# A change to a kernel

A Trainium2 kernel in raw Bass. Each change is traced through the code before it is run; then its result is given, and at the end why.

## The inputs

The reference program's inputs, by name, type and shape:

~~~text
L0_attn_x: float32 [16, 512, 256]
L0_attn_time_mix_k: float32 [1, 1, 256]
L0_attn_time_mix_v: float32 [1, 1, 256]
L0_attn_time_mix_r: float32 [1, 1, 256]
L0_attn_time_decay: float32 [16, 16]
L0_attn_time_first: float32 [16, 16]
L0_attn_Wk: float32 [256, 256]
L0_attn_Wv: float32 [256, 256]
L0_attn_Wr: float32 [256, 256]
L0_attn_Wo: float32 [256, 256]
L0_attn_ln_g: float32 [256]
L0_attn_ln_b: float32 [256]
L0_ffn_gate_weight: float32 [8, 256]
L0_ffn_w_gate: float32 [8, 128, 256]
L0_ffn_w_up: float32 [8, 128, 256]
L0_ffn_w_down: float32 [8, 256, 128]
L0_ffn_ws_gate: float32 [256, 256]
L0_ffn_ws_up: float32 [256, 256]
L0_ffn_ws_down: float32 [256, 256]
~~~

## The kernel

This version passes the check below.

~~~python
from contextlib import ExitStack
import concourse.bass as bass
from concourse import mybir
F32 = mybir.dt.float32
F16 = mybir.dt.float16
U32 = mybir.dt.uint32
ALU = mybir.AluOpType
ACT = mybir.ActivationFunctionType
P = 128
EPS = 1e-5
TOPK = 2
ROUTE_SCALE = 2.5
W_SCALE = 256.0
W_UNSCALE = 1.0 / W_SCALE
STEPS = 20
HALF = STEPS // 2
def upto(s, per=1, part=0):
    i, off = s
    return i * per + (off * per + part + 1)
def residuals(phase, s, n_seq):
    i, off = s
    if phase == "A":
        return 2 if isinstance(i, int) and i + off == 0 else i * 4 + off * 4
    return min(4 * (i + off) + 6, 4 * n_seq) if isinstance(i, int) else i * 4 + (off * 4 + 6)
def step_tables(n_chunks, n_shared):
    pe_mid = {0: [("r_proj", -1)], 2: [("scan_turn", -1)], 4: [("turn", -1, "o2")],
              5: [("out_proj", -1)], 7: [("turn", -1, "3")], 8: [("router", -1, "B")],
              10: [("router_turn", -1, "B"), ("turn", 1, "1")], 12: [("router", 1, "A")],
              16: [("router_turn", 1, "A")]}
    pe_post = {13: [("turn", 0, "2")], 17: [("kv_proj", 0, 0)], 18: [("kv_proj", 0, 1)]}
    act_pre = {18: [("k_copy", 0, 0)], 19: [("k_copy", 0, 1)]}
    act_post = {0: [("r_copy", -1, 0), ("r_copy", -1, 1)],
                2: [("o_copy", -1, 0), ("o_copy", -1, 1)],
                4: [("o_affine", -1, 0), ("o_affine", -1, 1), ("o_hi", -1, 0), ("o_hi", -1, 1)],
                7: [("x_hi", -1, "3", 0), ("x_hi", -1, "3", 1)],
                10: [("router_turned", -1, "B"), ("x_hi", 1, "1", 0), ("x_hi", 1, "1", 1)],
                13: [("mix_in", 0, 0), ("mix_in", 0, 1)],
                15: [("mix_hi", 0, 0), ("mix_hi", 0, 1)],
                16: [("router_turned", 1, "A"), ("mix_hi", 0, 2), ("mix_hi", 0, 3)],
                18: [("mix_hi", 0, 4), ("mix_hi", 0, 5)]}
    dve_pre = {0: [("scan", -1, 1)], 1: [("receptance", -1)],
               3: [("stats", -1, "o")], 5: [("o_lo", -1, 0), ("o_lo", -1, 1)],
               6: [("stats", -1, "3")], 8: [("x_lo", -1, "3", 0), ("x_lo", -1, "3", 1)],
               11: [("x_lo", 1, "1", 0), ("x_lo", 1, "1", 1)],
               12: [("stats", 0, "2")], 13: [("norm", 0, "2")], 14: [("shift_diff", 0)],
               15: [("mix", 0, 0), ("mix", 0, 1)], 16: [("mix", 0, 2), ("mix", 0, 3)],
               17: [("mix_lo", 0, 2), ("mix_lo", 0, 3)],
               18: [("kv", 0, 0), ("mix", 0, 4), ("mix", 0, 5)],
               19: [("kv", 0, 1), ("mix_lo", 0, 4), ("mix_lo", 0, 5)]}
    dve_post = {0: [("bonus", -1, 0), ("bonus", -1, 1)], 1: [("residual", -2, "B")],
                3: [("norm", -1, "o")], 4: [("stats", 1, "1")], 5: [("out_residual", -1)],
                6: [("norm", -1, "3")], 7: [("norm", 1, "1")],
                8: [("top2", -1, "B")], 9: [("combine", -1, "B")], 11: [("residual", 0, "A")], 12: [("top2", 1, "A")],
                14: [("combine", 1, "A")],
                16: [("mix_lo", 0, 0), ("mix_lo", 0, 1)],
                19: [("scan", 0, 0)]}
    tables = {e: [] for e in ("pe", "act", "dve", "pool", "sp")}
    for k in range(STEPS):
        f, c = ("A", k) if k < HALF else ("B", k - HALF)
        seq = 0 if f == "A" else -1
        back = {n: (("A", k - n, 0) if k - n < HALF else ("B", k - n - HALF, -1)) if k >= n
                else ("B", HALF + k - n, -2) for n in (1, 2)}
        pe = [("gate_up", seq, f, c)]
        pe += pe_mid.get(k, []) + [("down", back[2][2], back[2][0], back[2][1])] + pe_post.get(k, [])
        tables["pe"].append(pe)
        last = (back[1][2], back[1][0], back[1][1])
        tables["act"].append([("hidden_hi", *last)] + act_pre.get(k, []) + [("silu", seq, f, c)]
                             + act_post.get(k, []))
        weigh = [("weigh", seq, f, c)] if c >= n_shared else []
        tables["dve"].append([("hidden_lo", *last)] + dve_pre.get(k, []) + [("gated", seq, f, c)]
                             + weigh + dve_post.get(k, []))
        tables["pool"].append({3: [("rstd", -1, "o")], 4: [("rstd", 1, "1")], 6: [("rstd", -1, "3")],
                               8: [("route_exp", -1, "B")], 12: [("rstd", 0, "2"),
                               ("route_exp", 1, "A")]}.get(k, []))
        tables["sp"].append({1: [("load_norm", 1), ("store", -2)],
                             10: [("spread", -1, "B")], 11: [("load", 1)],
                              16: [("spread", 1, "A")]}.get(k, []))
    return tables
def program(nc, x, w_chunks, w_attn, w_router, channels, comb_dram, out):
    NSEQ, T, C = x.shape
    NCH = w_chunks.shape[0]
    KC = C // P
    NT = T // P
    NE = w_router.shape[2]
    NSH = NCH - NE
    GU = 2 * KC * P
    assert NCH == HALF and T == 512 and C == 256
    MIX_K, MIX_V, MIX_R, DECAY, FIRST, LN_G, LN_B = range(7)
    WAHEAD = 3
    HBUF = 5
    assert NCH % HBUF == 0 and NCH % 2 == 0
    PHASE = {"1": "A", "3": "B"}
    tables = step_tables(NCH, NSH)
    KINDS = {"gate_up": "chunk", "silu": "chunk", "gated": "chunk",
             "weigh": "chunk", "hidden_hi": "hidden", "hidden_lo": "hidden", "down": "down",
             "residual": "residual"}
    START, STOP, LAST = 1, NSEQ - 2, NSEQ - 1
    def kind(what, off):
        return KINDS.get(what, "prep" if off == 1 else "chain")
    ALL = ("chunk", "hidden", "down", "residual", "prep", "chain")
    FFN = ("chunk", "hidden", "down")
    REST = ("residual", "prep", "chain")
    prologue = [(-1, k, ALL) for k in range(STEPS)] + [(0, k, ALL) for k in range(HALF)]
    prologue += [(0, k, ("prep",)) for k in (10, 11, 12)]
    prologue += [(0, 10, ("hidden",)), (1, 0, ("chunk",)), (0, 10, ("down", "chain"))]
    prologue += [(0, k, ("prep",)) for k in (13, 14)]
    prologue += [(1, 1, FFN), (0, 11, ("down", "residual", "chain"))]
    prologue += [(0, k, ("prep",)) for k in range(15, STEPS)]
    chain = [(0, k, ("residual", "chain")) for k in range(12, STEPS)]
    chain += [(1, k, REST) for k in range(HALF)]
    for c in range(2, HALF):
        prologue.append((1, c, FFN))
        prologue += chain[len(chain) * (c - 2) // (HALF - 2):len(chain) * (c - 1) // (HALF - 2)]
    epilogue = [(STOP, k, ALL) for k in range(HALF, STEPS)] + [(LAST, k, ALL) for k in range(HALF)]
    chain = [(LAST, k, REST) for k in range(HALF, STEPS)]
    chain += [(LAST + 1, k, REST if k != 1 else ("prep", "chain")) for k in range(7)]
    for c in range(HALF):
        epilogue.append((LAST, HALF + c, FFN))
        epilogue += chain[len(chain) * c // HALF:len(chain) * (c + 1) // HALF]
    epilogue += [(LAST + 1, k, REST) for k in range(7, HALF)]
    epilogue += [(LAST + 1, 0, ("hidden",)), (LAST + 1, 10, ALL), (LAST + 1, 0, ("down",)),
                 (LAST + 1, 11, ALL), (LAST + 1, 1, ("down", "residual"))]
    epilogue += [(LAST + 1, k, ALL) for k in range(12, STEPS)]
    epilogue += [(LAST + 2, k, ALL) for k in range(2)]
    loop = [(0, k) for k in range(HALF, STEPS)] + [(1, k) for k in range(HALF)]
    def live(i, off):
        return not isinstance(i, int) or 0 <= i + off < NSEQ
    def walk(eng, table, do):
        def steps(some):
            for i, k, kinds in some:
                for what, off, *args in table[k]:
                    if live(i, off) and kind(what, off) in kinds:
                        do[what]((i, off), *args)
        steps(prologue)
        with eng.Fori(START, STOP) as i:
            for later, k in loop:
                for what, off, *args in table[k]:
                    do[what]((i, off + later), *args)
        steps(epilogue)
    def whole_stream(table):
        order = prologue + [(i + later, k, ALL) for i in range(START, STOP) for later, k in loop]
        for i, k, kinds in order + epilogue:
            for what, off, *args in table[k]:
                if live(i, off) and kind(what, off) in kinds:
                    yield what, i + off, args
    OUT_BANK, RING = 0, (2, 3, 4, 5, 6, 7)
    USES = {"gate_up": 2, "turn": 2, "scan_turn": 2, "out_proj": 2, "kv_proj": 2, "r_proj": 2,
            "router": 1, "router_turn": 1}
    PASSED = {"router_turn": 2}
    banks, before, held = {}, {}, {}
    n_ring = 0
    for what, seq, args in whole_stream(tables["pe"]):
        for b in range(USES.get(what, 0)):
            bank = RING[n_ring % len(RING)]
            n_ring += 1
            banks[what, *args, b, seq] = bank
            if bank in held:
                t, s = held[bank]
                before[what, *args, b, seq] = (t, s - seq)
            held[bank] = ((what, *args, b), seq)
        n_ring += PASSED.get(what, 0)
    IN_LOOP = NSEQ // 2
    assert all(banks[t] == banks[*t[:-1], IN_LOOP + 1] and before[t] == before[*t[:-1], IN_LOOP + 1]
               for t in banks if t[-1] == IN_LOOP)
    def at(s):
        i, off = s
        return i + off if isinstance(i, int) else IN_LOOP
    def bank_of(s, *task_b):
        return banks[*task_b, at(s)]
    with ExitStack() as ctx:
        def sb(name, shape, dt=F32):
            return ctx.enter_context(nc.sbuf_tensor(name, shape, dt))
        def sem(name):
            return ctx.enter_context(nc.semaphore(name))
        ps = ctx.enter_context(nc.psum_tensor("ps", [P, 8, 512], F32))
        w_hi = sb("w_hi", [P, NCH, GU + C], F16)
        w_lo = sb("w_lo", [P, NCH, GU + C], F16)
        a_hi = sb("a_hi", [P, 4, KC, C], F16)
        a_lo = sb("a_lo", [P, 4, KC, C], F16)
        r_hi = sb("r_hi", [P, KC, NE], F16)
        r_lo = sb("r_lo", [P, KC, NE], F16)
        r_stage = sb("r_stage", [P, KC, NE])
        chan = sb("chan", [P, 7, KC])
        decay = sb("decay", [P, KC])
        arena = sb("arena", [P, NCH * (GU + C) + 4 * KC * C])
        w_stage = arena[:, 0:NCH * (GU + C)].rearrange("p (c n) -> p c n", c=NCH)
        a_stage = arena[:, NCH * (GU + C):].rearrange("p (a k n) -> p a k n", a=4, k=KC)
        mix32 = arena[:, 0:6 * T].rearrange("p (j t) -> p j t", j=6)
        def tile_at(n):
            return arena[:, (6 + 2 * n) * T:(8 + 2 * n) * T].rearrange("p (m t) -> p m t", m=KC)
        diff, k_sb, kv_sb, state, r_sb, o_aff = (tile_at(n) for n in range(6))
        ident = sb("ident", [P, P])
        experts = sb("experts", [P, NT, TOPK, NE])
        neg_half = sb("neg_half", [P, NT])
        inv_e = sb("inv_e", [P, NT, TOPK])
        euler = sb("euler", [P, KC])
        eps_t = sb("eps_t", [P, NT])
        x0 = sb("x0", [P, NT, C])
        x_norm = sb("x_norm", [P, NT, C])
        x1 = sb("x1", [P, NT, C])
        x2 = sb("x2", [P, NT, C])
        x3 = sb("x3", [P, NT, C])
        o_tok = sb("o_tok", [P, NT, C])
        LNS = ("1", "2", "o", "3")
        normed = {n: sb(f"normed{n}", [P, NT, C]) for n in ("1", "2", "3")} | {"o": o_tok}
        ln_in = {"1": x_norm, "2": x1, "o": o_tok}
        stat = {n: sb(f"stat{n}", [P, NT, 6]) for n in LNS}
        mean_var = {n: sb(f"mean_var{n}", [P, NT, 2]) for n in LNS}
        var_eps = {n: sb(f"var_eps{n}", [P, NT]) for n in LNS}
        rstd_t = {n: sb(f"rstd{n}", [P, NT]) for n in LNS}
        xh = {f: sb(f"xh{f}", [P, KC, T], F16) for f in "AB"}
        xl = {f: sb(f"xl{f}", [P, KC, T], F16) for f in "AB"}
        shifted = sb("shifted", [P, KC, T + 1])
        mix_h = sb("mix_h", [P, 6, T], F16)
        mix_l = sb("mix_l", [P, 6, T], F16)
        oh = sb("oh", [P, KC, T], F16)
        ol = sb("ol", [P, KC, T], F16)
        silu_t = sb("silu_t", [P, 2, T])
        gated_t = sb("gated_t", [P, 2, T])
        hid = sb("hid", [P, 2, T])
        hid_h = sb("hid_h", [P, HBUF, T], F16)
        hid_l = sb("hid_l", [P, HBUF, T], F16)
        logits = {f: sb(f"logits{f}", [P, NT, NE]) for f in "AB"}
        best = {f: sb(f"best{f}", [P, NT, NE]) for f in "AB"}
        best_at = {f: sb(f"best_at{f}", [P, NT, NE], U32) for f in "AB"}
        p_exp = {f: sb(f"p_exp{f}", [P, NT, TOPK]) for f in "AB"}
        p_one = sb("p_one", [P, NT, TOPK])
        score = sb("score", [P, NT, TOPK])
        score_sum = sb("score_sum", [P, NT])
        score_eps = sb("score_eps", [P, NT])
        score_inv = sb("score_inv", [P, NT])
        share = sb("share", [P, NT, TOPK])
        chosen = sb("chosen", [P, NT, TOPK, NE])
        chosen_w = sb("chosen_w", [P, NT, TOPK, NE])
        comb = sb("comb", [P, NT, NE])
        comb_t = {f: sb(f"comb_t{f}", [NE, T]) for f in "AB"}
        AT_ONCE = 2
        spread_t = {f: sb(f"spread_t{f}", [P, NE, T]) for f in "AB"}
        w_in = [sem(f"w_in{c}") for c in range(NCH)]
        attn_in, router_in, chan_in = sem("attn_in"), sem("router_in"), sem("chan_in")
        x_in, x_norm_in, stored = sem("x_in"), sem("x_norm_in"), sem("stored")
        w_hi_done, w_split = sem("w_hi_done"), sem("w_split")
        const_set, consts = sem("const_set"), sem("consts")
        gate_done = {f: sem(f"gate_done{f}") for f in "AB"}
        up_done = {f: sem(f"up_done{f}") for f in "AB"}
        down_done = {f: sem(f"down_done{f}") for f in "AB"}
        comb_out = {f: sem(f"comb_out{f}") for f in "AB"}
        spread_in = {f: [sem(f"spread_in{f}{q}") for q in range(NE // AT_ONCE)] for f in "AB"}
        silu_done = {f: sem(f"silu_done{f}") for f in "AB"}
        gated_done = {f: sem(f"gated_done{f}") for f in "AB"}
        weigh_done = {f: sem(f"weigh_done{f}") for f in "AB"}
        hi_done = {f: sem(f"hi_done{f}") for f in "AB"}
        lo_done = {f: sem(f"lo_done{f}") for f in "AB"}
        residual_done, x2_done = sem("residual_done"), sem("x2_done")
        stats_done = {n: sem(f"stats_done{n}") for n in LNS}
        moments_done = {n: sem(f"moments_done{n}") for n in LNS}
        var_done = {n: sem(f"var_done{n}") for n in LNS}
        rstd_done = {n: sem(f"rstd_done{n}") for n in LNS}
        norm_done = {n: sem(f"norm_done{n}") for n in LNS}
        turned = {n: sem(f"turned{n}") for n in ("1", "2", "o2", "3")}
        turned_hi = {n: sem(f"turned_hi{n}") for n in ("1", "3")}
        turned_lo = {n: sem(f"turned_lo{n}") for n in ("1", "3")}
        mix_in_done, diff_done = sem("mix_in_done"), sem("diff_done")
        mix_done, mix_hi_done, mix_lo_done = sem("mix_done"), sem("mix_hi_done"), sem("mix_lo_done")
        k_done, v_done, r_done = sem("k_done"), sem("v_done"), sem("r_done")
        k_copied, r_copied = sem("k_copied"), sem("r_copied")
        kv_done, scan_done, bonus_done = sem("kv_done"), sem("scan_done"), sem("bonus_done")
        mixed_done, scan_turned, o_copied = sem("mixed_done"), sem("scan_turned"), sem("o_copied")
        o_affine_done, o_hi_done, o_lo_done = sem("o_affine_done"), sem("o_hi_done"), sem("o_lo_done")
        out_proj_done = sem("out_proj_done")
        router_done = {f: sem(f"router_done{f}") for f in "AB"}
        logits_out = {f: sem(f"logits_out{f}") for f in "AB"}
        max_done = {f: sem(f"max_done{f}") for f in "AB"}
        top2_done = {f: sem(f"top2_done{f}") for f in "AB"}
        exp_done = {f: sem(f"exp_done{f}") for f in "AB"}
        comb_step = {f: sem(f"comb_step{f}") for f in "AB"}
        comb_done = {f: sem(f"comb_done{f}") for f in "AB"}
        comb_turned = {f: sem(f"comb_turned{f}") for f in "AB"}
        comb_copied = {f: sem(f"comb_copied{f}") for f in "AB"}
        def x2_of(s):
            return x_norm if at(s) == LAST else x2
        def own_wait(eng, signal, value):
            eng.wait_ge(consts, 2)
            eng.wait_ge(signal, value)
        def silu_before(s, f, c):
            i, off = s
            if c >= 2:
                return s, f, c - 2
            prev, other = ((i, off - 2), "B") if f == "A" else ((i, off + 1), "A")
            if live(i, prev[1]):
                return prev, other, c + NCH - 2
            return ((i, off - 1), f, c + NCH - 2) if live(i, off - 1) else (None, f, c)
        def released(task, s):
            what, *args, b = task
            if what == "gate_up":
                f, c = args
                return (silu_done, gated_done)[b][f], upto(s, NCH, c)
            if what == "turn":
                n = args[0]
                if n == "2":
                    return mix_in_done, upto(s, KC, b)
                if n == "o2":
                    return o_affine_done, upto(s, KC, b)
                return turned_lo[n], upto(s, KC, b)
            if what == "scan_turn":
                return o_copied, upto(s, 2, b)
            if what == "out_proj":
                return x2_done, upto(s, 2, b)
            if what == "kv_proj":
                return (k_copied, kv_done)[b], upto(s, KC, args[0])
            if what == "r_proj":
                return r_copied, upto(s, KC, b)
            if what == "router":
                return logits_out[args[0]], upto(s)
            return comb_copied[args[0]], upto(s)
        block = ctx.enter_context(nc.Block())
        @block.sync
        def _(sp):
            x_tok = x.rearrange("s (j p) c -> s p j c", p=P)
            out_tok = out.rearrange("s (j p) c -> s p j c", p=P)
            def load_next(s):
                i, off = s
                if isinstance(i, int) and i + off == 0:
                    return
                sp.wait_ge(residual_done, residuals("A", (i, off - 1), NSEQ))
                sp.dma_start(x0[:], x_tok[i + off]).then_inc(x_in, 16)
            def store(s):
                i, off = s
                sp.wait_ge(residual_done, residuals("B", s, NSEQ))
                sp.dma_start(out_tok[i + off], x3[:]).then_inc(stored, 16)
            def load_norm(s):
                i, off = s
                if isinstance(i, int) and i + off == 0:
                    return
                sp.wait_ge(norm_done["1"], i + off)
                sp.dma_start(x_norm[:], x_tok[i + off]).then_inc(x_norm_in, 16)
            def spread(s, f):
                sp.wait_ge(comb_copied[f], upto(s))
                sp.dma_start(comb_dram[f], comb_t[f][:]).then_inc(comb_out[f], 16)
                sp.wait_ge(comb_out[f], upto(s, 16, 15))
                for q in range(NE // AT_ONCE):
                    some = slice(q * AT_ONCE, (q + 1) * AT_ONCE)
                    sp.dma_start(spread_t[f][:, some, :], comb_dram[f][some, :].partition_broadcast(P))\
                        .then_inc(spread_in[f][q], 16)
            sp.dma_start(x_norm[:], x_tok[0]).then_inc(x_norm_in, 16)
            sp.dma_start(r_stage[:], w_router).then_inc(router_in, 16)
            for c in range(0, NCH):
                sp.dma_start(w_stage[:, c, :], w_chunks[c]).then_inc(w_in[c], 16)
            sp.dma_start(x0[:], x_tok[0]).then_inc(x_in, 16)
            sp.dma_start(a_stage, w_attn).then_inc(attn_in, 16)
            walk(sp, tables["sp"], {"load": load_next, "load_norm": load_norm, "store": store,
                                    "spread": spread})
            sp.wait_ge(stored, 16 * NSEQ)
        @block.gpsimd
        def _(pool):
            g = nc.gpsimd
            g.memset(ident[:], 0.0).then_inc(const_set, 1)
            g.memset(neg_half[:], -0.5).then_inc(const_set, 1)
            g.memset(inv_e[:], 0.36787944117144233).then_inc(const_set, 1)
            g.memset(euler[:], 2.718281828459045).then_inc(const_set, 1)
            g.memset(shifted[:, :, 0:1], 0.0).then_inc(const_set, 1)
            g.memset(eps_t[:], EPS).then_inc(const_set, 1)
            pool.wait_ge(const_set, 6)
            g.affine_select(out=ident[:], in_=ident[:], compare_op=ALU.not_equal, fill=1.0, base=0,
                            pattern=[[-1, P]], channel_multiplier=1).then_inc(consts, 1)
            pool.wait_ge(chan_in, 16)
            g.tensor_tensor(decay[:], euler[:], chan[:, DECAY, :], ALU.pow).then_inc(consts, 1)
            def rstd(s, n):
                pool.wait_ge(moments_done[n], upto(s))
                g.tensor_tensor(var_eps[n][:], mean_var[n][:, :, 1], eps_t[:], ALU.add)\
                    .then_inc(var_done[n], 1)
                pool.wait_ge(var_done[n], upto(s))
                g.tensor_tensor(rstd_t[n][:], var_eps[n][:], neg_half[:], ALU.pow)\
                    .then_inc(rstd_done[n], 1)
            def route_exp(s, f):
                pool.wait_ge(top2_done[f], upto(s))
                g.tensor_tensor(p_exp[f][:], inv_e[:], best[f][:, :, 0:TOPK], ALU.pow)\
                    .then_inc(exp_done[f], 1)
            walk(pool, tables["pool"], {"rstd": rstd, "route_exp": route_exp})
        @block.tensor
        def _(pe):
            def bank_free(s, *task_b):
                if (*task_b, at(s)) in before:
                    task, rel = before[(*task_b, at(s))]
                    pe.wait_ge(*released(task, (s[0], s[1] + rel)))
                return bank_of(s, *task_b)
            def three(out_ap, hi_w, lo_w, hi_x, lo_x, first, last, lone):
                nc.tensor.matmul(out_ap, hi_w, hi_x, start=first, stop=False, skip_group_check=lone)
                nc.tensor.matmul(out_ap, lo_w, hi_x, start=False, stop=False, skip_group_check=lone)
                return nc.tensor.matmul(out_ap, hi_w, lo_x, start=False, stop=last,
                                        skip_group_check=lone)
            def gate_up(s, f, c):
                i, off = s
                if c == 0:
                    pe.wait_ge(turned_lo["1" if f == "A" else "3"], upto(s, KC, KC - 1))
                if f == "A" and isinstance(i, int) and i + off == 0:
                    pe.wait_ge(w_split, c + 2)
                for b, done in ((0, gate_done), (1, up_done)):
                    bank = bank_free(s, "gate_up", f, c, b)
                    for k in range(KC):
                        cols = slice(k * 2 * P + b * P, k * 2 * P + (b + 1) * P)
                        mm = three(ps[:, bank, :], w_hi[:, c, cols], w_lo[:, c, cols],
                                   xh[f][:, k, :], xl[f][:, k, :], k == 0, k == KC - 1, False)
                    mm.then_inc(done[f], 1)
            def down(s, f, c):
                i, off = s
                pe.wait_ge(lo_done[f], upto(s, NCH, c))
                if c == 0 and not (f == "A" and isinstance(i, int) and i + off == 0):
                    if f == "A":
                        pe.wait_ge(residual_done, i * 4 + (off * 4 - 2))
                    else:
                        v = i * 4 + (off * 4 + 4)
                        pe.wait_ge(residual_done, min(v, 4 * NSEQ - 2) if isinstance(i, int) else v)
                b = c % HBUF
                for j in range(NT):
                    tok = slice(j * P, (j + 1) * P)
                    half = ps[:, OUT_BANK + j // 2, (j % 2) * C:(j % 2 + 1) * C]
                    wh, wl = w_hi[:, c, GU:], w_lo[:, c, GU:]
                    nc.tensor.matmul(half, hid_h[:, b, tok], wh, start=(c == 0 and j % 2 == 0),
                                     stop=False, skip_group_check=True)
                    nc.tensor.matmul(half, hid_h[:, b, tok], wl, start=False, stop=False,
                                     skip_group_check=True)
                    mm = nc.tensor.matmul(half, hid_l[:, b, tok], wh, start=False,
                                          stop=(c == NCH - 1 and j % 2 == 1), skip_group_check=True)
                mm.then_inc(down_done[f], 1)
            def turn(s, n):
                pe.wait_ge(norm_done[n[0]], upto(s))
                for m in range(KC):
                    bank = bank_free(s, "turn", n, m)
                    for j in range(NT):
                        mm = nc.tensor.transpose(ps[:, bank, j * P:(j + 1) * P],
                                                 normed[n[0]][:, j, m * P:(m + 1) * P], ident[:])
                    mm.then_inc(turned[n], 1)
            def kv_proj(s, m):
                if m == 0:
                    pe.wait_ge(mix_lo_done, upto(s, 6, 3))
                    first_attn(s)
                for b, done in ((0, k_done), (1, v_done)):
                    bank = bank_free(s, "kv_proj", m, b)
                    project(bank, b, m).then_inc(done, 1)
            def project(bank, which, m):
                for k in range(KC):
                    cols = slice(m * P, (m + 1) * P)
                    mm = three(ps[:, bank, :], a_hi[:, which, k, cols], a_lo[:, which, k, cols],
                               mix_h[:, which * KC + k, :], mix_l[:, which * KC + k, :],
                               k == 0, k == KC - 1, False)
                return mm
            def first_attn(s):
                if isinstance(s[0], int) and sum(s) == 0:
                    pe.wait_ge(w_split, NCH + 2)
            def r_proj(s):
                pe.wait_ge(mix_lo_done, upto(s, 6, 5))
                for m in range(KC):
                    bank = bank_free(s, "r_proj", m)
                    project(bank, 2, m).then_inc(r_done, 1)
            def scan_turn(s):
                pe.wait_ge(mixed_done, upto(s))
                for b in range(2):
                    bank = bank_free(s, "scan_turn", b)
                    for j in range(2):
                        for m in range(KC):
                            t0 = (2 * b + j) * P
                            mm = nc.tensor.transpose(ps[:, bank, j * C + m * P:j * C + (m + 1) * P],
                                                     state[:, m, t0:t0 + P], ident[:])
                    mm.then_inc(scan_turned, 1)
            def out_proj(s):
                pe.wait_ge(o_lo_done, upto(s, KC, KC - 1))
                for b in range(2):
                    bank = bank_free(s, "out_proj", b)
                    for j in range(2):
                        tok = slice((2 * b + j) * P, (2 * b + j + 1) * P)
                        half = ps[:, bank, j * C:(j + 1) * C]
                        for k in range(KC):
                            nc.tensor.matmul(half, oh[:, k, tok], a_hi[:, 3, k, :],
                                             start=(k == 0 and j == 0), stop=False,
                                             skip_group_check=True)
                            nc.tensor.matmul(half, oh[:, k, tok], a_lo[:, 3, k, :], start=False,
                                             stop=False, skip_group_check=True)
                            mm = nc.tensor.matmul(half, ol[:, k, tok], a_hi[:, 3, k, :], start=False,
                                                  stop=(k == KC - 1 and j == 1),
                                                  skip_group_check=True)
                    mm.then_inc(out_proj_done, 1)
            def router(s, f):
                pe.wait_ge(turned_lo["1" if f == "A" else "3"], upto(s, KC, KC - 1))
                if f == "A" and isinstance(s[0], int) and sum(s) == 0:
                    pe.wait_ge(w_split, 1)
                bank = bank_free(s, "router", f, 0)
                for j in range(NT):
                    tok = slice(j * P, (j + 1) * P)
                    cell = ps[:, bank, j * NE:(j + 1) * NE]
                    for k in range(KC):
                        nc.tensor.matmul(cell, xh[f][:, k, tok], r_hi[:, k, :],
                                         start=(j == 0 and k == 0), stop=False, skip_group_check=True)
                        nc.tensor.matmul(cell, xh[f][:, k, tok], r_lo[:, k, :], start=False,
                                         stop=False, skip_group_check=True)
                        mm = nc.tensor.matmul(cell, xl[f][:, k, tok], r_hi[:, k, :], start=False,
                                              stop=(j == NT - 1 and k == KC - 1),
                                              skip_group_check=True)
                mm.then_inc(router_done[f], 1)
            def router_turn(s, f):
                pe.wait_ge(comb_done[f], upto(s))
                bank = bank_free(s, "router_turn", f, 0)
                for j in range(NT):
                    mm = nc.tensor.transpose(ps[0:NE, bank, j * P:(j + 1) * P], comb[:, j, :],
                                             ident[:])
                mm.then_inc(comb_turned[f], 1)
            pe.wait_ge(consts, 1)
            walk(pe, tables["pe"], {
                "gate_up": gate_up, "down": down, "turn": turn,
                "kv_proj": kv_proj, "r_proj": r_proj, "scan_turn": scan_turn, "out_proj": out_proj,
                "router": router, "router_turn": router_turn})
        @block.scalar
        def _(act):
            act.dma_start(chan[:], channels).then_inc(chan_in, 16)
            def split_weights(c):
                if c < 0:
                    act.wait_ge(router_in, 16)
                    nc.scalar.activation(r_hi[:], r_stage[:], ACT.Copy, scale=W_SCALE)\
                        .then_inc(w_hi_done, 1)
                elif c < NCH:
                    act.wait_ge(w_in[c], 16)
                    nc.scalar.activation(w_hi[:, c, :], w_stage[:, c, :], ACT.Copy, scale=W_SCALE)\
                        .then_inc(w_hi_done, 1)
                else:
                    act.wait_ge(attn_in, 16)
                    nc.scalar.activation(a_hi[:], a_stage, ACT.Copy, scale=W_SCALE)\
                        .then_inc(w_hi_done, 1)
            def silu(s, f, c):
                if f == "A" and isinstance(s[0], int) and sum(s) == 0:
                    if c + WAHEAD <= NCH:
                        split_weights(c + WAHEAD)
                act.wait_ge(gate_done[f], upto(s, NCH, c))
                last, lf, lc = silu_before(s, f, c)
                if last is not None:
                    act.wait_ge(gated_done[lf], upto(last, NCH, lc))
                nc.scalar.activation(silu_t[:, c % 2, :], ps[:, bank_of(s, "gate_up", f, c, 0), :],
                                     ACT.Silu, scale=W_UNSCALE).then_inc(silu_done[f], 1)
            def hidden_hi(s, f, c):
                if c < NSH:
                    act.wait_ge(gated_done[f], upto(s, NCH, c))
                else:
                    act.wait_ge(weigh_done[f], upto(s, NE, c - NSH))
                b = c % HBUF
                nc.scalar.copy(hid_h[:, b, :], hid[:, c % 2, :]).then_inc(hi_done[f], 1)
            def x_hi(s, n, m):
                act.wait_ge(turned[n], upto(s, KC, m))
                nc.scalar.copy(xh[PHASE[n]][:, m, :], ps[:, bank_of(s, "turn", n, m), :])\
                    .then_inc(turned_hi[n], 1)
            def mix_in(s, m):
                act.wait_ge(turned["2"], upto(s, KC, m))
                nc.scalar.copy(shifted[:, m, 1:T + 1], ps[:, bank_of(s, "turn", "2", m), :])\
                    .then_inc(mix_in_done, 1)
            def mix_hi(s, j):
                act.wait_ge(mix_done, upto(s, 6, j))
                nc.scalar.copy(mix_h[:, j, :], mix32[:, j, :]).then_inc(mix_hi_done, 1)
            def k_copy(s, m):
                act.wait_ge(k_done, upto(s, KC, m))
                nc.scalar.activation(k_sb[:, m, :], ps[:, bank_of(s, "kv_proj", m, 0), :], ACT.Copy,
                                     scale=W_UNSCALE).then_inc(k_copied, 1)
            def r_copy(s, m):
                act.wait_ge(r_done, upto(s, KC, m))
                nc.scalar.activation(r_sb[:, m, :], ps[:, bank_of(s, "r_proj", m), :], ACT.Copy,
                                     scale=W_UNSCALE).then_inc(r_copied, 1)
            def o_copy(s, b):
                act.wait_ge(scan_turned, upto(s, 2, b))
                nc.scalar.copy(o_tok[:, 2 * b:2 * b + 2, :],
                               ps[:, bank_of(s, "scan_turn", b), :].rearrange("p (j c) -> p j c", j=2))\
                    .then_inc(o_copied, 1)
            def o_affine(s, m):
                act.wait_ge(turned["o2"], upto(s, KC, m))
                nc.scalar.activation(o_aff[:, m, :], ps[:, bank_of(s, "turn", "o2", m), :], ACT.Identity,
                                     bias=chan[:, LN_B, m:m + 1], scale=chan[:, LN_G, m:m + 1])\
                    .then_inc(o_affine_done, 1)
            def o_hi(s, m):
                act.wait_ge(o_affine_done, upto(s, KC, m))
                nc.scalar.copy(oh[:, m, :], o_aff[:, m, :]).then_inc(o_hi_done, 1)
            def router_turned(s, f):
                act.wait_ge(comb_turned[f], upto(s))
                nc.scalar.copy(comb_t[f][:], ps[0:NE, bank_of(s, "router_turn", f, 0), :])\
                    .then_inc(comb_copied[f], 1)
            act.wait_ge(consts, 1)
            nc.scalar.activation(silu_t[:, 1, 0:1], ident[:, 0:1], ACT.Silu)
            for c in range(-1, WAHEAD):
                split_weights(c)
            act.wait_ge(chan_in, 16)
            walk(act, tables["act"], {
                "silu": silu, "hidden_hi": hidden_hi, "x_hi": x_hi, "mix_in": mix_in,
                "mix_hi": mix_hi, "k_copy": k_copy, "r_copy": r_copy, "o_copy": o_copy,
                "o_affine": o_affine, "o_hi": o_hi, "router_turned": router_turned})
        @block.vector
        def _(dve):
            v = nc.vector
            def split_weights(c):
                dve.wait_ge(w_hi_done, c + 2)
                if c < 0:
                    hi, lo, full = r_hi[:], r_lo[:], r_stage[:]
                elif c < NCH:
                    hi, lo, full = w_hi[:, c, :], w_lo[:, c, :], w_stage[:, c, :]
                else:
                    flat = "p a k n -> p (a k n)"
                    hi, lo, full = (a_hi[:].rearrange(flat), a_lo[:].rearrange(flat),
                                    a_stage.rearrange(flat))
                v.scalar_tensor_tensor(out=lo, in0=full, scalar=W_SCALE, in1=hi, op0=ALU.mult,
                                       op1=ALU.subtract).then_inc(w_split, 1)
            def gated(s, f, c):
                if f == "A" and isinstance(s[0], int) and sum(s) == 0:
                    if c + WAHEAD <= NCH:
                        split_weights(c + WAHEAD)
                dve.wait_ge(silu_done[f], upto(s, NCH, c))
                dve.wait_ge(up_done[f], upto(s, NCH, c))
                to = hid if c < NSH else gated_t
                v.scalar_tensor_tensor(out=to[:, c % 2, :], in0=ps[:, bank_of(s, "gate_up", f, c, 1), :],
                                       scalar=W_UNSCALE, in1=silu_t[:, c % 2, :], op0=ALU.mult,
                                       op1=ALU.mult).then_inc(gated_done[f], 1)
            def weigh(s, f, c):
                dve.wait_ge(gated_done[f], upto(s, NCH, c))
                dve.wait_ge(spread_in[f][(c - NSH) // AT_ONCE], upto(s, 16, 15))
                v.tensor_tensor(hid[:, c % 2, :], gated_t[:, c % 2, :],
                                spread_t[f][:, c - NSH, :], ALU.mult)\
                    .then_inc(weigh_done[f], 1)
            def hidden_lo(s, f, c):
                dve.wait_ge(hi_done[f], upto(s, NCH, c))
                b = c % HBUF
                v.tensor_tensor(hid_l[:, b, :], hid[:, c % 2, :], hid_h[:, b, :], ALU.subtract)\
                    .then_inc(lo_done[f], 1)
            def residual(s, f):
                i, off = s
                dve.wait_ge(down_done[f], upto(s, NCH, NCH - 1))
                if f == "A":
                    dve.wait_ge(x_in, upto(s, 16, 15))
                else:
                    dve.wait_ge(x2_done, upto(s, 2, 1))
                    if not (isinstance(i, int) and i + off == 0):
                        dve.wait_ge(stored, i * 16 + off * 16)
                src, dst = (x0, x1) if f == "A" else (x2_of(s), x3)
                for b in range(2):
                    v.scalar_tensor_tensor(
                        out=dst[:, 2 * b:2 * b + 2, :].rearrange("p j c -> p (j c)"),
                        in0=ps[:, OUT_BANK + b, :], scalar=0.5 * W_UNSCALE,
                        in1=src[:, 2 * b:2 * b + 2, :].rearrange("p j c -> p (j c)"),
                        op0=ALU.mult, op1=ALU.add).then_inc(residual_done, 1)
            def stats(s, n):
                of_all = upto(s) if isinstance(s[0], int) else dve.to_reg(upto(s))
                if n == "1":
                    dve.wait_ge(x_norm_in, upto(s, 16, 15))
                elif n == "2":
                    dve.wait_ge(residual_done, residuals("A", s, NSEQ))
                elif n == "o":
                    dve.wait_ge(o_copied, upto(s, 2, 1))
                else:
                    dve.wait_ge(x2_done, upto(s, 2, 1))
                x_in_ln = x2_of(s) if n == "3" else ln_in[n]
                for j in range(NT):
                    ins = v.bn_stats(out=stat[n][:, j, :], in_=x_in_ln[:, j, :])
                ins.then_inc(stats_done[n], 1)
                own_wait(dve, stats_done[n], of_all)
                for j in range(NT):
                    ins = v.bn_aggr(out=mean_var[n][:, j, :], in_=stat[n][:, j, :])
                ins.then_inc(moments_done[n], 1)
            def norm(s, n):
                dve.wait_ge(moments_done[n], upto(s))
                dve.wait_ge(rstd_done[n], upto(s))
                x_in_ln = x2_of(s) if n == "3" else ln_in[n]
                for j in range(NT):
                    ins = v.tensor_scalar(normed[n][:, j, :], x_in_ln[:, j, :],
                                          mean_var[n][:, j, 0:1], rstd_t[n][:, j:j + 1],
                                          ALU.subtract, ALU.mult)
                ins.then_inc(norm_done[n], 1)
            def x_lo(s, n, m):
                dve.wait_ge(turned_hi[n], upto(s, KC, m))
                v.tensor_tensor(xl[PHASE[n]][:, m, :], ps[:, bank_of(s, "turn", n, m), :],
                                xh[PHASE[n]][:, m, :], ALU.subtract).then_inc(turned_lo[n], 1)
            def shift_diff(s):
                dve.wait_ge(mix_in_done, upto(s, KC, KC - 1))
                v.tensor_tensor(diff, shifted[:, :, 1:T + 1], shifted[:, :, 0:T], ALU.subtract)\
                    .then_inc(diff_done, 1)
            def mix(s, j):
                which, m = divmod(j, KC)
                dve.wait_ge(diff_done, upto(s))
                v.scalar_tensor_tensor(out=mix32[:, j, :], in0=diff[:, m, :],
                                       scalar=chan[:, MIX_K + which, m:m + 1],
                                       in1=shifted[:, m, 0:T], op0=ALU.mult, op1=ALU.add)\
                    .then_inc(mix_done, 1)
            def mix_lo(s, j):
                dve.wait_ge(mix_hi_done, upto(s, 6, j))
                v.tensor_tensor(mix_l[:, j, :], mix32[:, j, :], mix_h[:, j, :], ALU.subtract)\
                    .then_inc(mix_lo_done, 1)
            def kv(s, m):
                dve.wait_ge(k_copied, upto(s, KC, m))
                dve.wait_ge(v_done, upto(s, KC, m))
                v.scalar_tensor_tensor(out=kv_sb[:, m, :], in0=ps[:, bank_of(s, "kv_proj", m, 1), :],
                                       scalar=W_UNSCALE, in1=k_sb[:, m, :], op0=ALU.mult,
                                       op1=ALU.mult).then_inc(kv_done, 1)
            def scan(s, m):
                dve.wait_ge(kv_done, upto(s, KC, m))
                v.tensor_tensor_scan(state[:, m, :], decay[:, m:m + 1].to_broadcast([P, T]),
                                     kv_sb[:, m, :], 0.0, ALU.mult, ALU.add).then_inc(scan_done, 1)
            def bonus(s, m):
                dve.wait_ge(scan_done, upto(s, KC, m))
                v.scalar_tensor_tensor(out=state[:, m, :], in0=kv_sb[:, m, :],
                                       scalar=chan[:, FIRST, m:m + 1], in1=state[:, m, :],
                                       op0=ALU.mult, op1=ALU.add).then_inc(bonus_done, 1)
            def receptance(s):
                dve.wait_ge(bonus_done, upto(s, KC, KC - 1))
                dve.wait_ge(r_copied, upto(s, KC, KC - 1))
                v.tensor_tensor(state, state, r_sb, ALU.mult).then_inc(mixed_done, 1)
            def o_lo(s, m):
                dve.wait_ge(o_hi_done, upto(s, KC, m))
                v.tensor_tensor(ol[:, m, :], o_aff[:, m, :], oh[:, m, :], ALU.subtract)\
                    .then_inc(o_lo_done, 1)
            def out_residual(s):
                for b in range(2):
                    dve.wait_ge(out_proj_done, upto(s, 2, b))
                    v.scalar_tensor_tensor(
                        out=x2_of(s)[:, 2 * b:2 * b + 2, :].rearrange("p j c -> p (j c)"),
                        in0=ps[:, bank_of(s, "out_proj", b), :], scalar=W_UNSCALE,
                        in1=x1[:, 2 * b:2 * b + 2, :].rearrange("p j c -> p (j c)"),
                        op0=ALU.mult, op1=ALU.add).then_inc(x2_done, 1)
            def top2(s, f):
                dve.wait_ge(router_done[f], upto(s))
                v.tensor_scalar(logits[f][:].rearrange("p j e -> p (j e)"),
                                ps[:, bank_of(s, "router", f, 0), 0:NT * NE], W_UNSCALE, None, ALU.mult)\
                    .then_inc(logits_out[f], 1)
                own_wait(dve, logits_out[f], upto(s))
                for j in range(NT):
                    ins = v.max(out=best[f][:, j, :], in_=logits[f][:, j, :])
                ins.then_inc(max_done[f], 1)
                own_wait(dve, max_done[f], upto(s))
                for j in range(NT):
                    ins = v.max_index(out=best_at[f][:, j, :], in_max=best[f][:, j, :],
                                      in_values=logits[f][:, j, :])
                ins.then_inc(top2_done[f], 1)
            def combine(s, f):
                all_ = [P, NT, TOPK, NE]
                dve.wait_ge(exp_done[f], upto(s))
                v.tensor_scalar(p_one[:], p_exp[f][:], 1.0, None, ALU.add).then_inc(comb_step[f], 1)
                v.tensor_tensor(chosen[:], experts[:],
                                best_at[f][:, :, 0:TOPK].unsqueeze(3).to_broadcast(all_),
                                ALU.is_equal).then_inc(comb_step[f], 1)
                dve.wait_ge(comb_step[f], upto(s, 8, 0))
                v.reciprocal(score[:], p_one[:]).then_inc(comb_step[f], 1)
                dve.wait_ge(comb_step[f], upto(s, 8, 2))
                v.tensor_tensor(score_sum[:], score[:, :, 0], score[:, :, 1], ALU.add)\
                    .then_inc(comb_step[f], 1)
                dve.wait_ge(comb_step[f], upto(s, 8, 3))
                v.tensor_scalar(score_eps[:], score_sum[:], 1e-20, None, ALU.add)\
                    .then_inc(comb_step[f], 1)
                dve.wait_ge(comb_step[f], upto(s, 8, 4))
                v.reciprocal(score_inv[:], score_eps[:]).then_inc(comb_step[f], 1)
                dve.wait_ge(comb_step[f], upto(s, 8, 5))
                v.scalar_tensor_tensor(out=share[:], in0=score[:], scalar=ROUTE_SCALE,
                                       in1=score_inv[:].unsqueeze(2).to_broadcast([P, NT, TOPK]),
                                       op0=ALU.mult, op1=ALU.mult).then_inc(comb_step[f], 1)
                dve.wait_ge(comb_step[f], upto(s, 8, 6))
                v.tensor_tensor(chosen_w[:], chosen[:],
                                share[:].unsqueeze(3).to_broadcast(all_), ALU.mult)\
                    .then_inc(comb_step[f], 1)
                dve.wait_ge(comb_step[f], upto(s, 8, 7))
                v.tensor_tensor(comb[:], chosen_w[:, :, 0, :], chosen_w[:, :, 1, :], ALU.add)\
                    .then_inc(comb_done[f], 1)
            for e in range(NE):
                v.memset(experts[:, :, :, e], float(e))
            for c in range(-1, WAHEAD):
                split_weights(c)
            dve.wait_ge(consts, 2)
            walk(dve, tables["dve"], {
                "gated": gated, "weigh": weigh, "hidden_lo": hidden_lo, "residual": residual,
                "stats": stats, "norm": norm, "x_lo": x_lo, "shift_diff": shift_diff, "mix": mix,
                "mix_lo": mix_lo, "kv": kv, "scan": scan, "bonus": bonus, "receptance": receptance,
                "o_lo": o_lo, "out_residual": out_residual, "top2": top2, "combine": combine})
def kernel(**inputs):
    import numpy as np
    import concourse.bacc as bacc
    from concourse.bass_utils import run_bass_kernel_spmd
    a = {k: np.asarray(v) for k, v in inputs.items()}
    C = a["L0_attn_x"].shape[-1]
    KC = C // P
    def lhs(w):
        return w.T.reshape(KC, P, -1).transpose(1, 0, 2)
    chunks = []
    shared = a["L0_ffn_ws_gate"].shape[0] // P
    for c in range(shared):
        rows = slice(c * P, (c + 1) * P)
        chunks.append((a["L0_ffn_ws_gate"][rows], a["L0_ffn_ws_up"][rows],
                       a["L0_ffn_ws_down"][:, rows]))
    for e in range(a["L0_ffn_w_gate"].shape[0]):
        chunks.append((a["L0_ffn_w_gate"][e], a["L0_ffn_w_up"][e], a["L0_ffn_w_down"][e]))
    w_chunks = np.stack([
        np.concatenate([np.concatenate([lhs(g), lhs(u)], axis=2).reshape(P, -1), d.T], axis=1)
        for g, u, d in chunks])
    w_attn = np.stack([lhs(a[f"L0_attn_{n}"]) for n in ("Wk", "Wv", "Wr", "Wo")], axis=1)
    channels = np.stack([a[f"L0_attn_{n}"].reshape(KC, P).T for n in (
        "time_mix_k", "time_mix_v", "time_mix_r", "time_decay", "time_first", "ln_g", "ln_b")],
        axis=1)
    arrays = {"x": a["L0_attn_x"], "w_chunks": w_chunks, "w_attn": w_attn,
              "w_router": lhs(a["L0_ffn_gate_weight"]), "channels": channels}
    arrays = {f"in_{k}_dram": np.ascontiguousarray(v) for k, v in arrays.items()}
    nc = bacc.Bacc("TRN2", target_bir_lowering=False, num_devices=1)
    args = [nc.dram_tensor(k, v.shape, mybir.dt.from_np(v.dtype), kind="ExternalInput").ap()
            for k, v in arrays.items()]
    out = nc.dram_tensor("out_0_dram", a["L0_attn_x"].shape, F32, kind="ExternalOutput").ap()
    comb_dram = {f: nc.dram_tensor(f"comb{f}", [a["L0_ffn_w_gate"].shape[0], a["L0_attn_x"].shape[1]],
                                   F32).ap() for f in "AB"}
    program(nc, *args, comb_dram, out)
    r = run_bass_kernel_spmd(nc, [arrays], core_ids=[0])
    return r.results[0]["out_0_dram"]
~~~

## The check

Each version is built for the chip and then run in the instruction-level simulator with its race detector on. The run must end, and the outputs must be finite and agree with the reference within bounds. A version can fail by a data race, a semaphore race, a deadlock, NaN or inf, wrong values, a read of memory that it has not written, or a refusal by the build. The simulator fills memory that was never written with NaN and refuses most reads of bytes that still belong to an earlier tile. The race detector takes semaphore waits and drains, with what follows from them, as order. Queue order serves between TensorE's matmuls and transposes, except in the row-tile case below; on another engine it does not order a compute instruction's write after an earlier compute instruction's read, whatever the distance. It also counts as data races, when nothing orders them, two engines on one PSUM bank and 32-partition quadrant, reads included; two matmuls from different row tiles of one tiling mode into one bank and quadrant; and two Pool instructions in which different Q7 cores both read or both write the same 16 partitions, the cores being counted from each operand's start partition. A wait on an engine's compute instruction covers its earlier compute instructions. Most reads of SBUF or PSUM bytes last written under another tensor's name are refused, padding included.

## Change 1, to the kernel above

~~~diff
--- before.py
+++ after.py
@@ -91,36 +91,35 @@
     assert NCH % HBUF == 0 and NCH % 2 == 0
     PHASE = {"1": "A", "3": "B"}
     tables = step_tables(NCH, NSH)
-    KINDS = {"gate_up": "chunk", "silu": "chunk", "gated": "chunk",
-             "weigh": "chunk", "hidden_hi": "hidden", "hidden_lo": "hidden", "down": "down",
+    KINDS = {"gate_up": "products", "silu": "values", "gated": "values", "weigh": "values",
+             "hidden_hi": "hidden", "hidden_lo": "hidden", "down": "down",
              "residual": "residual"}
     START, STOP, LAST = 1, NSEQ - 2, NSEQ - 1
+    BESIDE_FIRST = ([12], [13], [14, 15], [16, 17], [18, 19, 0, 1], [2, 3, 4], [5, 6], [7], [8], [9])
+    BESIDE_LAST = ([12], [13], [14, 15], [16, 17], [18, 19, 0, 1], [2, 3], [4], [5], [6], [7, 8, 9])
     def kind(what, off):
         return KINDS.get(what, "prep" if off == 1 else "chain")
-    ALL = ("chunk", "hidden", "down", "residual", "prep", "chain")
-    FFN = ("chunk", "hidden", "down")
+    FFN = ("products", "values", "hidden", "down")
     REST = ("residual", "prep", "chain")
-    prologue = [(-1, k, ALL) for k in range(STEPS)] + [(0, k, ALL) for k in range(HALF)]
-    prologue += [(0, k, ("prep",)) for k in (10, 11, 12)]
-    prologue += [(0, 10, ("hidden",)), (1, 0, ("chunk",)), (0, 10, ("down", "chain"))]
-    prologue += [(0, k, ("prep",)) for k in (13, 14)]
-    prologue += [(1, 1, FFN), (0, 11, ("down", "residual", "chain"))]
-    prologue += [(0, k, ("prep",)) for k in range(15, STEPS)]
-    chain = [(0, k, ("residual", "chain")) for k in range(12, STEPS)]
-    chain += [(1, k, REST) for k in range(HALF)]
-    for c in range(2, HALF):
-        prologue.append((1, c, FFN))
-        prologue += chain[len(chain) * (c - 2) // (HALF - 2):len(chain) * (c - 1) // (HALF - 2)]
+    ALL = FFN + REST
+    def beside(iteration, first, chain_of, steps_beside, kinds_of):
+        order = []
+        for c, steps in enumerate(steps_beside):
+            order.append((iteration, first + c, ("products",)))
+            order += [(chain_of + (k < HALF), k, kinds_of(k)) for k in steps]
+            order.append((iteration, first + c, ("values", "hidden", "down")[:c + 1]))
+        return order
+    prologue = [(-1, k, ALL) for k in range(13)] + [(0, 0, ALL)]
+    prologue += [(-1, k, ALL) for k in range(13, STEPS)] + [(0, k, ALL) for k in range(1, HALF)]
+    prologue += [(0, 10, ("prep",)), (0, 10, ("hidden", "down")), (0, 11, ("prep",)),
+                 (0, 12, ("prep",)), (0, 11, ("down", "residual"))]
+    prologue += [(0, k, ("prep",)) for k in range(13, STEPS)]
+    prologue += beside(1, 0, 0, BESIDE_FIRST, lambda k: REST if k < HALF else ("chain",))
     epilogue = [(STOP, k, ALL) for k in range(HALF, STEPS)] + [(LAST, k, ALL) for k in range(HALF)]
-    chain = [(LAST, k, REST) for k in range(HALF, STEPS)]
-    chain += [(LAST + 1, k, REST if k != 1 else ("prep", "chain")) for k in range(7)]
-    for c in range(HALF):
-        epilogue.append((LAST, HALF + c, FFN))
-        epilogue += chain[len(chain) * c // HALF:len(chain) * (c + 1) // HALF]
-    epilogue += [(LAST + 1, k, REST) for k in range(7, HALF)]
-    epilogue += [(LAST + 1, 0, ("hidden",)), (LAST + 1, 10, ALL), (LAST + 1, 0, ("down",)),
-                 (LAST + 1, 11, ALL), (LAST + 1, 1, ("down", "residual"))]
-    epilogue += [(LAST + 1, k, ALL) for k in range(12, STEPS)]
+    epilogue += [(LAST, 10, ("hidden", "down")), (LAST, 11, ("down", "residual"))]
+    epilogue += beside(LAST, HALF, LAST, BESIDE_LAST, lambda k: REST if k != 1 else ("prep", "chain"))
+    epilogue += [(LAST + 1, 0, ("hidden", "down")), (LAST + 1, 1, ("down", "residual"))]
+    epilogue += [(LAST + 1, k, ALL) for k in range(HALF, STEPS)]
     epilogue += [(LAST + 2, k, ALL) for k in range(2)]
     loop = [(0, k) for k in range(HALF, STEPS)] + [(1, k) for k in range(HALF)]
     def live(i, off):
@@ -160,6 +159,10 @@
             held[bank] = ((what, *args, b), seq)
         n_ring += PASSED.get(what, 0)
     IN_LOOP = NSEQ // 2
+    for later, k in loop:
+        for what, off, *args in tables["pe"][k]:
+            for b in range(USES.get(what, 0)):
+                assert len({before[what, *args, b, i + later + off] for i in range(START, STOP)}) == 1
     assert all(banks[t] == banks[*t[:-1], IN_LOOP + 1] and before[t] == before[*t[:-1], IN_LOOP + 1]
                for t in banks if t[-1] == IN_LOOP)
     def at(s):
@@ -658,6 +661,9 @@
                     ins = v.bn_aggr(out=mean_var[n][:, j, :], in_=stat[n][:, j, :])
                 ins.then_inc(moments_done[n], 1)
             def norm(s, n):
+                if n == "1" and at(s) == 0:
+                    for c in range(-1, 1):
+                        split_weights(c)
                 dve.wait_ge(moments_done[n], upto(s))
                 dve.wait_ge(rstd_done[n], upto(s))
                 x_in_ln = x2_of(s) if n == "3" else ln_in[n]
@@ -666,6 +672,9 @@
                                           mean_var[n][:, j, 0:1], rstd_t[n][:, j:j + 1],
                                           ALU.subtract, ALU.mult)
                 ins.then_inc(norm_done[n], 1)
+                if n == "1" and at(s) == 0:
+                    for c in range(1, WAHEAD):
+                        split_weights(c)
             def x_lo(s, n, m):
                 dve.wait_ge(turned_hi[n], upto(s, KC, m))
                 v.tensor_tensor(xl[PHASE[n]][:, m, :], ps[:, bank_of(s, "turn", n, m), :],
@@ -760,8 +769,6 @@
                     .then_inc(comb_done[f], 1)
             for e in range(NE):
                 v.memset(experts[:, :, :, e], float(e))
-            for c in range(-1, WAHEAD):
-                split_weights(c)
             dve.wait_ge(consts, 2)
             walk(dve, tables["dve"], {
                 "gated": gated, "weigh": weigh, "hidden_lo": hidden_lo, "residual": residual,
~~~

### Trace

1. The diff, hunk by hunk.
 - KINDS: "chunk" splits into "products" (gate_up) and "values" (silu, gated, weigh).
 - prologue and epilogue are rebuilt with `beside`, BESIDE_FIRST and BESIDE_LAST. This alters the issue order on all five engines, and the PSUM ring banks 2–7.
 - A new assertion compares `before` over all loop iterations.
 - `norm` runs split_weights(-1), (0) before its waits and (1), (2) after, at sequence 0. The calls ahead of the walk go.

2. Weight splits. DVE formerly issued c = -1..2 before `dve.wait_ge(consts, 2)`. Now they come with ("norm",1,"1") at s=(-1,1), step 7 of iteration -1. ACT still issues hi for -1..2 before its walk, waiting only on router_in and w_in. DVE waits `w_hi_done >= c+2`, which is 1, 2, 3, 4 in order. The first gated, at (0,0), calls split_weights(3), so the order -1,0,1,2,3,...,10 holds if step 7 of -1 precedes (0,0). It does: `range(13)` of -1 comes first. `w_split` counts c+2 at gate_up, and the router at step 12 of -1 needs 1. stats "1" (step 4) precedes norm and depends only on x_norm_in and consts, so nothing circles.

3. Does norm run at sequence 0 only once, and does `at(s)==0` misfire in the loop? In the loop `at` gives IN_LOOP = NSEQ//2, which is nonzero. split -1,0 are placed before the rstd wait, and Pool's rstd does not depend on them.

4. The start: -1 steps 0..12, then (0,0), then -1 steps 13..19. Live tasks in -1 are off=1, among them turn at 10, router A at 12, then top2 at 12 (dve_post), route_exp at 12, combine at 14, router_turn, router_turned and spread at 16. (0,0) includes gate_up A0, silu A0, gated A0; its "hidden_hi" for (-1,B,9) is not live. down back[2] at k=0 has sequence -2, not live; kv_proj is in steps 17 and 18 at sequence -1 for iteration -1, not live. Does gated A0 on DVE, now before combine, wait on anything later? It needs silu_done, then gate_up, then turned_lo (step 11) and w_split 2. ACT silu A0 runs split_weights(3) awaiting w_in[3]. No circle. combine at 14 follows on DVE; PE router_turn waits comb_done; ACT order is silu, then router_turned. Consistent.

5. Ring banks there. PE order: turn "1"(0) (2 slots: banks 2,3), router A (4), gate_up A0 (5,6), router_turn (7, then PASSED 2 skips banks 2,3), gate_up A1 (4,5). Bank 4 is held by the router, released by logits_out in top2 at step 12, earlier. Bank 5 is held by gate_up A0 b=0, released by silu.

6. Next, the prologue after (0,9). The A steps run down A0 at k=2 up to A7 at 9. Then (0,10) prep: turn "1" for sequence 1 on PE, x_hi on ACT at 10; SP spread -1 is chain with off -1, so not included. Then (0,10) hidden/down: hidden of (0,A,9) and down back[2] = A8. (0,11) prep: x_lo on DVE; SP ("load",1) is off 1, so kind prep, and load waits `residual_done >= residuals("A",(0,0))` = 2. residual A runs at (0,11) as kind residual, later in the list; SP waits, others proceed. Nothing on DVE before that residual needs x0 of sequence 1. Next is (0,12) prep: router(1), top2, route_exp. The router waits turned_lo for 1, which x_lo at 11 gives. PE then does down A9 with lo_done from hidden_lo in (0,10). The `residual` on (0,11): dve waits down_done 10. Order holds.

7. x_norm reload: load_norm at step 1 of iteration 0 waits `norm_done["1"] >= 1`; stats 1 at sequence 1 happens at (0,4), norm at (0,7). Their turn is at (0,10). xh["A"] is overwritten by x_hi for sequence 1 in (0,10): its last reader is gate_up A9 of sequence 0, from (0,9). What orders ACT's xh write after that PE read? x_hi waits turned["1"], whose transposes follow gate_up A9 in PE order, and a wait covers earlier instructions. xl is written on DVE after turned_hi, which follows from it.

8. (0,13..19) prep: step 14 combine, 16 router_turn, router_turned, spread. Spread overwrites spread_tA for sequence 1; its readers are weigh of sequence 0, steps up to 9. Spread waits comb_copied(1), after comb_done on DVE, after those weighs. Good. comb_dram reuse follows likewise.

9. `beside(1,0,0,BESIDE_FIRST)`. Pieces: c=0 emits (1,0) products, then step 12 with ("chain",), then (1,0) `[:1]` = values. c=1: (1,1) products, step 13, then values, hidden: hidden of A0, in hidden_hi ahead of silu. c=2: (1,2) products, steps 14,15, then values, hidden, down: down A0. Kinds in (1,c): at (1,0) hidden is (0,B,9), live, but it is excluded at c=0 by the slice, and B of sequence 0 has its chunks at (1,10). back at k=0 gives sequence 0-off -1+1=0, B9: correctly not issued here since c=0 has only values; at c=1, hidden back[1] is A0. down at k=1 is B9 and excluded.

10. Does down A0 of sequence 1 at c=2 meet an OUT_BANK wait? `down` c=0, f=="A" waits residual_done >= i*4+off*4-2 = 2 with sequence 1; residual A(0) gave 2. Subsequent order of residual signals for the start: A0 (2), then A(1) at (1,11) (4), then B(0) at loop or prologue? `residuals("A")` for i+off=1 is 4, and B(0) is 4*0+6=6. B chunks of sequence 0 are in loop iteration 1 at k=10..19, off -1. That matches the old order.

11. Steps 12..19 of 0 and 0..9 of 1 as chain. List: 12,13,14+15,16+17,18+19+0+1,2+3+4,5+6,7,8,9. All present once. kinds: k<HALF REST, which at (1,k) includes ("residual",-2,"B") at 1, not live (sequence -1), prep stats at 4, norm at 7, load_norm at 1, store at 1 (-2, not live). Step 10 and 11 chain tasks: off -1 only or residual; spread -1 at 10 not live; ("residual",0,"A") done. Good. Chain turn at 13 of "2", off 0: stats "2" at 12 needs residual A(0) = 2. Step 14 combine(off 1) is not repeated, as ("chain",) excludes prep.

12. Ordering inside c groups, PE against DVE/ACT. For (1,c) PE: gate_up first, then chain PE, then down; ACT chain, then hidden_hi, silu. gate_up A c waits bank release of a task six slots back. Slots from (0,13..): router_turn A(1) takes one plus PASSED 2; turn(1) and router A(1) precede. Then gate_up A0, [turn 2 x2 in step 13 falls after A1], gate_up A1, turn2, A2, A3, [17 kv_proj 0], A4, kv_proj 1, r_proj... A1's holder six slots back: A0 takes p,p+1; A1 p+2,p+3; turn2 p+4,p+5; A2 p+6,p+7 held by A0, released by silu/gated A0 in values at c=0. A3 at p+8 held by A1, values at c=1. kv0 at p+10 held by turn2, mix_in in step 13. A4 p+12: A2, values at c=2. kv1 p+14: A3, whose values come at the end of c=3, before. r_proj(step 0 of iteration 1) p+16: kv0, released by k_copy (ACT 18 pre) and kv (DVE 18 pre), earlier than r_proj's consumers. PE does A4 products then kv1 (18), r_proj (0). A5 p+20? A4 p+12,13; kv0 p+10,11; so kv1 p+14,15; r_proj p+16,17; A5 p+18,19 held by A4, values at the end of c=4. scan_turn (2) p+20 held by kv1, turn o2 (4) p+22 held by r_proj, A6 p+24 held by A5.

13. Is kv_proj dependent on mix_lo 3 at DVE step 17, in the same c=3 group? ACT mix_hi 2,3 are in 16, DVE mix_lo 2,3 in 17, PE kv0 in 17 post. Consistent. In c=4, r_proj needs mix_lo 5 (19). r_copy, bonus (0) and receptance (1) follow. o_aff, o_tok stay ordered as before.

14. One question: hid and silu reuse. hidden_hi for A c runs ahead of silu c+1 in each group, and `silu_before` waits on gated of c-2; gated c writes hid[c%2], read by hidden_lo c-2. hidden_lo(c-1) precedes gated c on DVE, and silu c waits nothing of hidden.

15. That DVE write after read must be ordered: gated c waits silu_done c and up_done c. hid[c%2] was last read by hidden_lo c-2 on DVE.ACT closes it: silu c follows hidden_hi c-1, which waits gated c-1, and that follows hidden_lo c-2 on DVE; a wait covers earlier instructions. The new groups keep hidden before silu.

16. Epilogue: (LAST,0..9) ALL, then `(LAST, 10, ("hidden", "down"))` and `(LAST, 11, ("down", "residual"))`, finishing A8, A9 and residual A. BESIDE_LAST begins at 12. Which chain tasks does step 10 hold? `("router_turn", -1, "B")`, `("router_turned", -1, "B")` and `10: [("spread", -1, "B")]`. With off -1, `kind` returns "chain", and the sequence is LAST-1, live. The removed list had `(LAST, k, REST) for k in range(HALF, STEPS)`, which included step 10. The new one gives (LAST,10) only products, values, hidden and down. No other entry runs them: (STOP,10) serves LAST-2, (LAST+1,10) serves LAST.

17. Consequence: spread_in["B"][q] has 16*(LAST-1) when (LAST,10+NSH) reaches weigh, which waits `upto(s, 16, 15)` = 16*LAST. The next spread, for LAST, sits at (LAST+1,10) and waits comb_copied["B"] = LAST+1. That needs later DVE work (combine of LAST), queued behind the blocked weigh. DVE cannot go on; PE then stalls on gated or lo_done. combine at (LAST,9) did run, so only the turn and spread are lost.

18. The new loop assertion: a loop body takes 66 ring slots, 11 rounds of 6. The prologue tail (turn 3, A8, router B, A9) matches the loop's tail, so first-trip holders agree. The build should accept.

19. Forecast: the prologue's new overlaps close on the printed waits; the dropped step-10 chain in the epilogue leaves weigh of sequence LAST-1 waiting on an increment that never comes, on every schedule. A hang is expected first.

Verdict before the run: it deadlocks (chance of passing: 4 in 100).

### Result

The version deadlocked.

~~~text
DeadlockException: Deadlock detected!
simulate(): machine quiescent with 21 timeline(s) still parked — deadlock:
  core 0 I-158: parked on SemWait { wait: SyncWait { sync_type: semaphore, id: 146, ant_name: Some("residual_done"), wait_mode: sem_ge_imm, wait_value: Some(62), wait_reg: None }, receive_overhead_ns: 0 }
  core 0 I-2677: parked on SemWait { wait: SyncWait { sync_type: semaphore, id: 180, ant_name: Some("mix_lo_done"), wait_mode: sem_ge_imm, wait_value: Some(94), wait_reg: None }, receive_overhead_ns: 12 }
  core 0 I-267: parked on SemWait { wait: SyncWait { sync_type: semaphore, id: 154, ant_name: Some("moments_doneo"), wait_mode: sem_ge_imm, wait_value: Some(16), wait_reg: None }, receive_overhead_ns: 35 }
  core 0 I-3892: parked on SemWait { wait: SyncWait { sync_type: semaphore, id: 178, ant_name: Some("mix_done"), wait_mode: sem_ge_imm, wait_value: Some(93), wait_reg: None }, receive_overhead_ns: 8 }
  core 0 I-5295: parked on SemWait { wait: SyncWait { sync_type: semaphore, id: 132, ant_name: Some("spread_inB0"), wait_mode: sem_ge_imm, wait_value: Some(240), wait_reg: None }, receive_overhead_ns: 7 }
[cut]
~~~

## Trying a fix

Steps 16 and 17 found it: `spread_inB0` at 240 is 16*15, the `weigh` of sequence 14, whose step-10 chain nobody issues. The repair must issue turn, copy and spread before that `weigh`; the existing `(LAST, 10, ...)` entry suffices. Step 11 drops no live chain.

~~~diff
--- before.py
+++ after.py
@@ -117,5 +117,5 @@
     prologue += beside(1, 0, 0, BESIDE_FIRST, lambda k: REST if k < HALF else ("chain",))
     epilogue = [(STOP, k, ALL) for k in range(HALF, STEPS)] + [(LAST, k, ALL) for k in range(HALF)]
-    epilogue += [(LAST, 10, ("hidden", "down")), (LAST, 11, ("down", "residual"))]
+    epilogue += [(LAST, 10, ("hidden", "down", "chain")), (LAST, 11, ("down", "residual"))]
     epilogue += beside(LAST, HALF, LAST, BESIDE_LAST, lambda k: REST if k != 1 else ("prep", "chain"))
     epilogue += [(LAST + 1, 0, ("hidden", "down")), (LAST + 1, 1, ("down", "residual"))]
~~~

`combine` of sequence 14 precedes at (LAST, 9), so `router_turn`, `router_turned` and `spread` can run, giving `spread_in` its sixteenth increment set less one, 240. The turn now precedes `gate_up` B0 and shifts the epilogue's ring banks; its bank comes from the second half of turn "3", released by `turned_lo`, and later holders are released in earlier groups. A race hidden behind the deadlock remains the main risk. Chance of passing: 88 in 100.

The patched version passed the check.

The pass confirms the cause: the patch cures it in the program; the patched version was not run on a chip. The forecast's "sixteenth increment set less one" is the fifteenth: 15*16. Its "later holders are released in earlier groups" is false for `r_proj`: `k_copy` and `kv` of step 18 release the first `kv_proj` banks in its own group. `router_turn` now precedes `gate_up` B0, unlike in the loop; `[10, 12]` opening `BESIDE_LAST` would keep the loop's order of the two (not run).

## Why change 1 failed

The code decides the case: a wait for a count needs enough increments that do not depend on the waiter's progress. Here only the `spread` of sequence 15 was left to raise `spread_inB0` to 240, and it waits for `comb_copied["B"]` at 16, which needs `combine` on the blocked DVE and the lost `router_turned`. Before the change, `REST` over `range(HALF, STEPS)` issued the chain of step 10 in iteration LAST. A chip would hang as well (not run); the Trainium skill's page on debugging hangs lists unsatisfiable semaphore waits as a cause.

The trace in hindsight. The trace's forecast was right, by the true cause; steps 16 and 17 decided it.

Step 1's "on all five engines" is false: Pool's live tasks come in the same order in both versions, and SP's change only by the lost `spread`.

Step 2's "waiting only on router_in and w_in" leaves out `act.wait_ge(consts, 1)`, which ACT passes before those splits.

Step 9 is false in "(1,0) hidden is (0,B,9), live" and "gives sequence 0-off -1+1=0": for k=0, `back[1]` has offset -2, so the sequence is 1-2 = -1, not live. By the same offset, step 4's "(-1,B,9)" at (0,0) has sequence 0-2 = -2 in place of -1; it is not live, as that step says.

Step 14 is false for routed chunks in "gated c writes hid[c%2]": `to = hid if c < NSH else gated_t`, and `weigh` writes `hid`. Step 15's "which waits gated c-1" likewise holds for c-1 < NSH; otherwise `hidden_hi` waits `weigh_done`.

Step 17's "PE then stalls on gated or lo_done" is false: the message shows `mix_lo_done` 94, a value `kv_proj` waits for. Its "only the turn and spread are lost" leaves out `router_turned`, which is lost too.

The run settles step 18: the build accepted the assertion.

To carry over. When a list of scheduled steps is rewritten with filters by kind, check for each removed entry that every live task of that step, at both ends of the sequence, is still issued exactly once, and that it can run without the progress of any wait that counts it.
